# A change to a kernel

A Trainium2 kernel in Tile for eight cores. Each change is traced through the code before it is run; then its result is given, and at the end why.

## The inputs

From the reference program:

~~~python
kernel_name = 'mk_macaron_d1_jaxref_r4_3ccc56'
~~~

The reference program's inputs, by name, type and shape, before any split over the cores:

~~~text
L0_attn_x: bfloat16 [8, 512, 256]
L0_attn_wq_w: bfloat16 [256, 256]
L0_attn_wk_w: bfloat16 [256, 256]
L0_attn_wv_w: bfloat16 [256, 256]
L0_attn_q_norm_w: bfloat16 [256]
L0_attn_k_norm_w: bfloat16 [256]
L0_attn_alpha_w: bfloat16 [1, 16384]
L0_attn_theta_w: bfloat16 [1, 16384]
L0_attn_eta_w: bfloat16 [1, 16384]
L0_attn_mem_w0: bfloat16 [512, 256]
L0_attn_mem_w1: bfloat16 [256, 512]
L0_attn_mem_ln_w: bfloat16 [256]
L0_ffn_router_w: bfloat16 [256, 8]
L0_ffn_router_b: bfloat16 [8]
L0_ffn_sw1: bfloat16 [256, 512]
L0_ffn_sb1: bfloat16 [512]
L0_ffn_sw2: bfloat16 [512, 256]
L0_ffn_sb2: bfloat16 [256]
L0_ffn_rw1: bfloat16 [8, 256, 512]
L0_ffn_rb1: bfloat16 [8, 512]
L0_ffn_rw2: bfloat16 [8, 512, 256]
L0_ffn_rb2: bfloat16 [8, 256]
~~~

## The kernel

This version passes the check below.

~~~python
from concourse import mybir
from concourse.masks import make_identity
BF = mybir.dt.bfloat16
F32 = mybir.dt.float32
I32 = mybir.dt.int32
ALU = mybir.AluOpType
ACT = mybir.ActivationFunctionType
AX = mybir.AxisListType.X
G8 = [list(range(8))]
AXES = ("core_a", "core_b", "hbm")
NCH = 8
MAGIC = 1585592812.0 + 30000.0
RP, RQ, RC = 3.335, 5.0016, 0.375
def input_shard_spec():
    return {
        "L0_attn_x": (AXES, None, None),
        "L0_attn_mem_w0": (AXES, None),
        "L0_attn_mem_w1": (None, AXES),
    }
def kernel(tc, ins, outs):
    nc = tc.nc
    out = outs[0]
    I = lambda n: ins["L0_" + n][:]
    V, S, P, T = nc.vector, nc.scalar, nc.gpsimd, nc.tensor
    with tc.sbuf_pool(name="const", bufs=1) as cp, tc.sbuf_pool(name="wk", bufs=1) as wk, \
            tc.sbuf_pool(name="wk2", bufs=2) as wk2, tc.sbuf_pool(name="sm", bufs=2) as sm, \
            tc.psum_pool(name="ps", bufs=1) as pp:
        UPT = ["hps", "ysum"]
        def ct(shape, dt, name):
            return cp.tile(shape, dt, name=name)
        X0 = ct([128, 4, 256], BF, "X0")
        nc.sync.dma_start(out=X0[:], in_=I("attn_x")[0].rearrange("(j p) d -> p j d", p=128))
        warm = ct([128, 1], F32, "warm")
        V.memset(warm[:], 0.0)
        S.activation(warm[:], warm[:], ACT.Gelu)
        rw = ct([128, 2, 8], BF, "rw")
        nc.sync.dma_start(out=rw[:], in_=I("ffn_router_w").rearrange("(k p) e -> p k e", p=128))
        rbr = ct([1, 8], BF, "rbr")
        nc.sync.dma_start(out=rbr[:], in_=I("ffn_router_b").unsqueeze(0))
        b1raw = ct([36, 128], BF, "b1raw")
        b2 = ct([9, 256], BF, "b2")
        nc.sync.dma_start(out=b1raw[0:32], in_=I("ffn_rb1").rearrange("e (m p) -> (e m) p", p=128))
        nc.sync.dma_start(out=b1raw[32:36], in_=I("ffn_sb1").rearrange("(m p) -> m p", p=128))
        nc.sync.dma_start(out=b2[0:8], in_=I("ffn_rb2"))
        nc.sync.dma_start(out=b2[8:9], in_=I("ffn_sb2").unsqueeze(0))
        w1 = [ct([128, 2, 512], BF, f"w1_{e}") for e in range(9)]
        w2 = [ct([128, 4, 256], BF, f"w2_{e}") for e in range(9)]
        wraw = {nm: ct([128, 2, 256], BF, f"w{nm}raw") for nm in ("q", "k", "v")}
        m0raw = ct([64, 256], BF, "m0raw")
        m1raw = ct([128, 2, 64], BF, "m1raw")
        aw = ct([128, 3, 256], BF, "aw")
        nraw = ct([1, 2, 256], BF, "nraw")
        lnraw = ct([2, 128], BF, "lnraw")
        def load_w(nm):
            nc.sync.dma_start(out=wraw[nm][:], in_=I(f"attn_w{nm}_w").rearrange("(k p) h -> p k h", p=128))
        for e in range(9):
            s1 = I("ffn_rw1")[e] if e < 8 else I("ffn_sw1")
            s2 = I("ffn_rw2")[e] if e < 8 else I("ffn_sw2")
            nc.sync.dma_start(out=w1[e][:], in_=s1.rearrange("(k p) h -> p k h", p=128))
            nc.sync.dma_start(out=w2[e][:], in_=s2.rearrange("(k p) h -> p k h", p=128))
            if e == 4:
                load_w("k")
                load_w("v")
            if e == 6:
                nc.sync.dma_start(out=nraw[:, 0, :], in_=I("attn_q_norm_w").unsqueeze(0))
                nc.sync.dma_start(out=nraw[:, 1, :], in_=I("attn_k_norm_w").unsqueeze(0))
                nc.sync.dma_start(out=lnraw[:], in_=I("attn_mem_ln_w").rearrange("(k p) -> k p", p=128))
                nc.sync.dma_start(out=m0raw[:], in_=I("attn_mem_w0"))
                nc.sync.dma_start(out=m1raw[:], in_=I("attn_mem_w1").rearrange("(k p) h -> p k h", p=128))
        for i, nm in enumerate(("alpha", "eta", "theta")):
            for h in range(2):
                nc.sync.dma_start(out=aw[64 * h:64 * h + 64, i, :], in_=I(f"attn_{nm}_w")[0].rearrange("(n d) -> n d", d=256))
        load_w("q")
        ident = ct([128, 128], BF, "ident")
        make_identity(nc, ident[:])
        onesD = ct([128, 128], BF, "onesD")
        V.memset(onesD[:], 1.0 / 256)
        onesf = ct([128, 128], F32, "onesf")
        V.memset(onesf[:], 1.0)
        ones1 = ct([1, 128], BF, "ones1")
        V.memset(ones1[:], 1.0)
        hm = ct([128, 2, 128], F32, "hm")
        V.memset(hm[:], 0.0)
        V.memset(hm[0:64, 0, :], 1.0)
        V.memset(hm[64:128, 1, :], 1.0)
        mhalf = ct([128, 1], F32, "mhalf")
        V.memset(mhalf[:], -0.5)
        phalf = ct([128, 1], F32, "phalf")
        V.memset(phalf[:], 0.5)
        def rsq(dst, src, scale, eps, n):
            tmp = sm.tile([128, n], F32, name=f"rsq{n}")
            V.tensor_scalar(out=tmp[:], in0=src, scalar1=scale, scalar2=eps, op0=ALU.mult, op1=ALU.add)
            P.tensor_tensor(out=dst, in0=tmp[:], in1=mhalf[:].broadcast_to((128, n)), op=ALU.pow)
        class Cyc:
            def __init__(self, tags):
                self.tags, self.i = tags, 0
            def __call__(self, shape, dt, name):
                self.i += 1
                return pp.tile(shape, dt, name=name, tag=self.tags[self.i % len(self.tags)])
        pro_up, pro_dn = Cyc(["bu0", "bu1", "hps", "ysum"]), Cyc(["bd", "yp0", "yp1", "misc"])
        def tp(dst, src, k, m, q=pro_dn):
            t_ = q([128, 512], BF, "tpp")
            T.transpose(t_[0:m, 0:k], src, ident[0:k, 0:k])
            V.tensor_copy(dst, t_[0:m, 0:k])
        b1 = ct([128, 36], F32, "b1")
        wT = {nm: ct([128, 2, 256], BF, f"w{nm}T") for nm in ("q", "k", "v")}
        lnM = ct([128, 2], F32, "lnM0")
        nbc = ct([128, 2, 256], F32, "nbc")
        Wb = wk2.tile([128, 512], BF, name="Wb")
        M = wk2.tile([128, 512], F32, name="M")
        def prep_w(nm):
            for a in range(2):
                t_ = pro_dn([128, 256], BF, "tpp")
                for b in range(2):
                    T.transpose(t_[:, 128 * b:128 * b + 128], wraw[nm][:, b, 128 * a:128 * a + 128], ident[:])
                V.tensor_copy(wT[nm][:, a, :], t_[:])
        def prep_misc():
            tp(lnM[:], lnraw[:], 2, 128)
            nps = pro_dn([128, 512], F32, "nps")
            T.matmul(nps[:], lhsT=ones1[:], rhs=nraw[:].rearrange("o a d -> o (a d)"), start=True, stop=True)
            V.tensor_copy(nbc[:].rearrange("p a d -> p (a d)"), nps[:])
        def prep_mem():
            for k in range(2):
                tp(Wb[:, 64 * k:64 * k + 64], m0raw[:, 128 * k:128 * k + 128], 64, 128)
                dupw = sm.tile([128, 2, 64], BF, name="dupw")
                P.tensor_copy(dupw[:], m1raw[:, k, :].unsqueeze(1).broadcast_to((128, 2, 64)))
                tp(Wb[:, 256 + 128 * k:384 + 128 * k], dupw[:].rearrange("p a b -> p (a b)"), 128, 128)
            P.tensor_copy(Wb[:, 128:256], m1raw[:].rearrange("p a b -> p (a b)"))
            P.tensor_copy(M[:], Wb[:])
        xTs = ct([128, 4, 2, 128], BF, "xTs")
        wE = [ct([128, 9], F32, f"wE{j}") for j in range(4)]
        def ln_a(X):
            st = sm.tile([128, 6], F32, name="st")
            V.bn_stats(out=st[:], in_=X)
            mv = sm.tile([128, 2], F32, name="mv")
            V.bn_aggr(out=mv[:], in_=st[:])
            rstd = sm.tile([128, 1], F32, name="rstd")
            rsq(rstd[:], mv[:, 1:2], 1.0, 1e-5, 1)
            return mv, rstd
        def ln_b(X, mv, rstd):
            nmr = sm.tile([128, 1], F32, name="nmr")
            V.scalar_tensor_tensor(out=nmr[:], in0=mv[:, 0:1], scalar=-1.0, in1=rstd[:], op0=ALU.mult, op1=ALU.mult)
            hi = sm.tile([128, 256], BF, name="hi")
            V.tensor_scalar(out=hi[:], in0=X, scalar1=rstd[:], scalar2=nmr[:], op0=ALU.mult, op1=ALU.add)
            return nmr, hi
        def pre(j, X, acc, up, dn):
            mv, rstd = ln_a(X)
            yield
            nmr, hi = ln_b(X, mv, rstd)
            xf = wk.tile([128, 256], F32, name="xf")
            P.tensor_scalar(out=xf[:], in0=X, scalar1=rstd[:], scalar2=nmr[:], op0=ALU.mult, op1=ALU.add)
            lo = wk.tile([128, 256], BF, name="lo")
            P.tensor_tensor(out=lo[:], in0=xf[:], in1=hi[:], op=ALU.subtract)
            yield
            tp_ = up([128, 4, 128], BF, "tpx")
            for k in range(2):
                T.transpose(tp_[:, k, :], hi[:, 128 * k:128 * k + 128], ident[:])
            S.copy(xTs[:, j], tp_[:, 0:2])
            yield
            tp_ = up([128, 4, 128], BF, "tpx")
            for k in range(2):
                T.transpose(tp_[:, 2 + k, :], lo[:, 128 * k:128 * k + 128], ident[:])
            xl = wk.tile([128, 2, 128], BF, name="xl")
            V.tensor_copy(xl[:], tp_[:, 2:4])
            yield
            lgp = dn([128, 8], F32, "lgp")
            for k in range(2):
                T.matmul(lgp[:], lhsT=xTs[:, j, k, :], rhs=rw[:, k, :], start=(k == 0), stop=False)
            for k in range(2):
                T.matmul(lgp[:], lhsT=xl[:, k, :], rhs=rw[:, k, :], start=False, stop=False)
            T.matmul(lgp[:], lhsT=ones1[:], rhs=rbr[:], start=False, stop=True)
            yield
            lg = sm.tile([128, 8], F32, name="lg")
            V.tensor_copy(lg[:], lgp[:])
            mx = sm.tile([128, 8], F32, name="mx")
            V.max(out=mx[:], in_=lg[:])
            d = sm.tile([128, 8], F32, name="d")
            V.tensor_scalar(out=d[:], in0=lg[:], scalar1=mx[:, 0:1], scalar2=None, op0=ALU.subtract)
            yield
            th = sm.tile([128, 8], F32, name="th")
            S.activation(th[:], d[:], ACT.Tanh, scale=0.5)
            yield
            den = sm.tile([128, 8], F32, name="den")
            V.tensor_scalar(out=den[:], in0=th[:], scalar1=-1.0, scalar2=1.0, op0=ALU.mult, op1=ALU.add)
            V.reciprocal(den[:], den[:])
            ex = sm.tile([128, 8], F32, name="ex")
            V.scalar_tensor_tensor(out=ex[:], in0=th[:], scalar=1.0, in1=den[:], op0=ALU.add, op1=ALU.mult)
            sme = sm.tile([128, 1], F32, name="sme")
            V.reduce_sum(out=sme[:], in_=ex[:], axis=AX)
            V.tensor_scalar(out=sme[:], in0=sme[:], scalar1=2.0, scalar2=None, op0=ALU.mult)
            V.reciprocal(sme[:], sme[:])
            V.scalar_tensor_tensor(out=ex[:], in0=lg[:], scalar=mx[:, 1:2], in1=ex[:], op0=ALU.is_ge, op1=ALU.mult)
            w = wE[j]
            V.memset(w[:, 8:9], 0.5)
            V.tensor_scalar(out=w[:, 0:8], in0=ex[:], scalar1=sme[:], scalar2=None, op0=ALU.mult)
            wb = sm.tile([128, 9], BF, name="wb")
            V.tensor_copy(wb[:], w[:])
            yield
            wTp = dn([128, 128], BF, "wTp")
            T.transpose(wTp[0:9, :], wb[:], ident[:])
            wTs = sm.tile([9, 128], BF, name="wTs")
            V.tensor_copy(wTs[:], wTp[0:9, :])
            yield
            bp = dn([128, 256], F32, "bp")
            T.matmul(bp[:], lhsT=wTs[:], rhs=b2[:], start=True, stop=True)
            V.tensor_tensor(out=acc, in0=bp[:], in1=X, op=ALU.add)
            yield
        def up_u(j, e, up, tag):
            u_ = up([128, 4, 128], F32, "up")
            for m in range(4):
                for k in range(2):
                    T.matmul(u_[:, m, :], lhsT=w1[e][:, k, 128 * m:128 * m + 128], rhs=xTs[:, j, k, :], start=(k == 0), stop=(k == 1))
            h1 = wk2.tile([128, 4, 128], BF, name="h1", tag=tag)
            for m in range(4):
                S.activation(h1[:, m, :], u_[:, m, :], ACT.Gelu, bias=b1[:, 4 * e + m:4 * e + m + 1])
            return h1
        def dn_u(e, h1, dn):
            d_ = dn([128, 256], F32, "dn")
            for m in range(4):
                T.matmul(d_[:], lhsT=h1[:, m, :], rhs=w2[e][:, m, :], start=(m == 0), stop=(m == 3))
            return d_
        def acc_u(j, e, d_, acc, fin):
            V.scalar_tensor_tensor(out=(fin if e == 8 else acc), in0=d_[:], scalar=wE[j][:, e:e + 1], in1=acc, op0=ALU.mult, op1=ALU.add)
        def experts(j, acc, fin, up, dn, tag="h1"):
            h1 = up_u(j, 0, up, tag)
            for e in range(9):
                yield "P"
                hn = up_u(j, e + 1, up, tag) if e < 8 else None
                d_ = dn_u(e, h1, dn)
                h1 = hn
                yield "D"
                acc_u(j, e, d_, acc, fin)
        def run(g):
            for _ in g:
                pass
        nrm_all = [ct([128, 8, 1], F32, f"nrm{t}") for t in range(NCH)]
        dln_all = [ct([128, 8, 2], F32, f"dln{t}") for t in range(NCH)]
        kk_all = [ct([128, 2048], BF, f"kka{t}") for t in range(NCH)]
        kT_all = [t_[:, 0:1024].rearrange("p (k R n) -> p k R n", k=2, R=8) for t_ in kk_all]
        ktm_all = [t_[:, 1024:2048].rearrange("p (b d) -> p b d", b=4) for t_ in kk_all]
        yr = [ct([128, 8, 128], BF, f"yr{t}") for t in range(2)]
        dyT_all = [ct([128, 2, 8, 64], BF, f"dyTa{t}") for t in range(2)]
        dytm_all = [ct([128, 4, 256], BF, f"dytma{t}") for t in range(2)]
        sc_all = [ct([128, 8, 4], F32, f"sc_all{j}") for j in range(4)]
        fW0 = ct([128, 2, 8, 64], BF, "fW0")
        fW1 = ct([128, 4, 256], BF, "fW1")
        fX = [kk_all[j][:].rearrange("p (R d) -> p R d", R=8) for j in range(4)]
        shared = [t_[:] for t_ in nrm_all + dln_all + kk_all + yr + dyT_all + dytm_all + sc_all + [fW0, fW1]]
        X1 = ct([128, 4, 256], F32, "X1")
        ktm = ct([128, 4, 256], BF, "ktm")
        kTo = ct([128, 8, 2, 64], BF, "kTo")
        VK = ct([128, 8, 2, 64], F32, "VK")
        qtm = ct([128, 4, 256], F32, "qtm")
        qT = ct([128, 4, 2, 128], BF, "qT")
        xn2Ts = ct([128, 4, 2, 128], BF, "xn2Ts")
        beta = ct([128, 8], F32, "beta")
        eta = ct([128, 8], F32, "eta")
        cth = ct([128, 8], F32, "cth")
        with tc.collective(replica_groups=G8, shared_outs=shared, sems=70) as cc:
            semi = [0]
            def bc(dst, src, acq, **kw):
                s_ = cc.sems[semi[0]]
                semi[0] += 1
                n = cc.remote_dma_broadcast_einops(dst, src, remote_sem=s_, **kw)
                cc.wait_inc(s_, n, acquire=[acq])
            def rms_a(nm, j, dn):
                ps = dn([128, 256], F32, "pj")
                for k in range(2):
                    T.matmul(ps[:], lhsT=xn2Ts[:, j, k, :], rhs=wT[nm][:, k, :], start=(k == 0), stop=(k == 1))
                th = wk.tile([128, 256], F32, name="pth")
                S.activation(th[:], ps[:], ACT.Tanh, scale=0.5)
                return ps, th
            def rms_b(ps, th):
                u = sm.tile([128, 256], F32, name="pu_")
                V.scalar_tensor_tensor(out=u[:], in0=th[:], scalar=1.0, in1=ps[:], op0=ALU.add, op1=ALU.mult)
                return u
            def rms_c(u):
                ms = sm.tile([128, 1], F32, name="ms")
                jk = wk.tile([128, 256], BF, name="junk")
                S.activation(jk[:], u[:], ACT.Square, accum_out=ms[:])
                return ms
            def rms_d(ms):
                r = sm.tile([128, 1], F32, name="pr")
                rsq(r[:], ms[:], 1.0 / 256, 4e-6, 1)
                return r
            def rms_e(widx, r, u, dst):
                V.scalar_tensor_tensor(out=dst, in0=u[:], scalar=r[:], in1=nbc[:, widx, :], op0=ALU.mult, op1=ALU.mult)
            def kv_block(j, up, dn):
                X = X1[:, j, :]
                mv, rstd = ln_a(X)
                yield "XD"
                nmr, hi = ln_b(X, mv, rstd)
                yield "P"
                tp_ = up([128, 2, 128], BF, "tpx2")
                for k in range(2):
                    T.transpose(tp_[:, k, :], hi[:, 128 * k:128 * k + 128], ident[:])
                S.copy(xn2Ts[:, j], tp_[:])
                yield "D"
                dots = sm.tile([128, 3], F32, name="dots")
                for i in range(3):
                    junk = sm.tile([128, 256], BF, name="junk2")
                    V.scalar_tensor_tensor(out=junk[:], in0=hi[:], scalar=1.0, in1=aw[:, i, :], op0=ALU.mult, op1=ALU.mult, accum_out=dots[:, i:i + 1])
                yield "P"
                ps, th = rms_a("k", j, dn)
                yield "XD"
                u = rms_b(ps, th)
                yield "P"
                ms = rms_c(u)
                kps = up([128, 512], F32, "kps")
                dps = kps[:, 256:262].rearrange("p (a b) -> p a b", b=3)
                for h in range(2):
                    T.matmul(dps[:, h, :], lhsT=hm[:, h, :], rhs=dots[:], start=True, stop=True)
                ps = kps[:, 0:256].rearrange("p (a b) -> p a b", b=128)
                for k in range(2):
                    for kk in range(2):
                        T.matmul(ps[:, k, :], lhsT=wT["v"][:, kk, 128 * k:128 * k + 128], rhs=xn2Ts[:, j, kk, :], start=(kk == 0), stop=(kk == 1))
                th = wk.tile([128, 2, 128], F32, name="vth")
                S.activation(th[:], ps, ACT.Tanh, scale=0.5)
                yield "XD"
                r = rms_d(ms)
                sc = sm.tile([128, 2, 3], F32, name="sc")
                V.tensor_copy(sc[:], dps)
                scs = sm.tile([128, 2, 2], F32, name="scs")
                V.tensor_copy(scs[:], sc[:, :, 0:2])
                bc(sc_all[j][:], scs[:].rearrange("p h i -> p (h i)"), sc_all[j][:], repeat="R p f -> S p R f")
                vv = wk.tile([128, 2, 128], F32, name="vv")
                V.scalar_tensor_tensor(out=vv[:], in0=th[:], scalar=1.0, in1=ps, op0=ALU.add, op1=ALU.mult)
                yield "XD"
                rms_e(1, r, u, ktm[:, j, :])
                for h in range(2):
                    t = 2 * j + h
                    bc(ktm_all[t], ktm[64 * h:64 * h + 64, j, :], ktm_all[t], repeat="R (a b) f -> S (R a) b f", sizes=dict(b=4))
                yield "P"
                t_ = up([128, 2, 128], BF, "tpk")
                for k in range(2):
                    T.transpose(t_[:, k, :], ktm[:, j, 128 * k:128 * k + 128], ident[:])
                S.copy(kTo[:, 2 * j:2 * j + 2].rearrange("p c k n -> p k c n"), t_[:].rearrange("p k (c n) -> p k c n", n=64))
                yield "XD"
                for h in range(2):
                    t = 2 * j + h
                    bc(kT_all[t], kTo[:, t], kT_all[t], repeat="R p k f -> S p k R f")
                for k in range(2):
                    V.scalar_tensor_tensor(out=VK[:, 2 * j:2 * j + 2, k, :], in0=vv[:, k, :].rearrange("p (c n) -> p c n", n=64), scalar=0.5, in1=kTo[:, 2 * j:2 * j + 2, k, :], op0=ALU.mult, op1=ALU.subtract)
                be = sm.tile([128, 4], F32, name="be")
                V.reduce_sum(out=be[:], in_=sc_all[j][:].rearrange("p R c -> p c R"), axis=AX)
                yield "P"
                tht = sm.tile([128, 4], F32, name="tht")
                S.activation(tht[:], be[:], ACT.Tanh, scale=0.5 / 8)
                tht2 = sm.tile([128, 2], F32, name="tht2")
                S.activation(tht2[:], sc[:, :, 2], ACT.Tanh, scale=0.5)
                yield "XD"
                tv = tht[:].rearrange("p (h i) -> p i h", i=2)
                V.tensor_scalar(out=beta[:, 2 * j:2 * j + 2], in0=tv[:, 0], scalar1=-0.5, scalar2=0.5, op0=ALU.mult, op1=ALU.add)
                V.tensor_scalar(out=eta[:, 2 * j:2 * j + 2], in0=tv[:, 1], scalar1=0.5, scalar2=0.5, op0=ALU.mult, op1=ALU.add)
                c0 = 0.5 * 0.01 * 2.0 / 131072.0
                V.tensor_scalar(out=cth[:, 2 * j:2 * j + 2], in0=tht2[:], scalar1=c0, scalar2=c0, op0=ALU.mult, op1=ALU.add)
            def q_block(j, up, dn):
                ps, th = rms_a("q", j, dn)
                yield "XD"
                u = rms_b(ps, th)
                yield "P"
                ms = rms_c(u)
                yield "XD"
                r = rms_d(ms)
                yield "XD"
                rms_e(0, r, u, qtm[:, j, :])
                qb = sm.tile([128, 256], BF, name="qb")
                V.tensor_copy(qb[:], qtm[:, j, :])
                P.tensor_tensor(out=qtm[:, j, :], in0=qtm[:, j, :], in1=X1[:, j, :], op=ALU.add)
                yield "P"
                t_ = up([128, 2, 128], BF, "tpq")
                for k in range(2):
                    T.transpose(t_[:, k, :], qb[:, 128 * k:128 * k + 128], ident[:])
                S.copy(qT[:, j], t_[:])
            class Thread:
                def __init__(self, gens):
                    self.gens, self.i, self.kind = gens, 0, None
                    self.win = -1
                    self.fresh()
                def fresh(self):
                    if self.i < len(self.gens):
                        self.g, self.kind, self.need = self.gens[self.i]
                    else:
                        self.g, self.kind, self.need = None, None, None
                def ready(self, cls=None):
                    if self.g is None or (self.need is not None and not done[self.need]):
                        return False
                    if "X" in self.kind and self.win == cur[0]:
                        return False
                    return cls is None or cls in self.kind
                def step(self):
                    self.win = cur[0]
                    try:
                        self.kind = next(self.g)
                        self.need = None
                    except StopIteration:
                        done[self.i_name()] = True
                        self.i += 1
                        self.fresh()
                def i_name(self):
                    return self.names[self.i]
            done = {}
            cur = [0]
            def window():
                cur[0] += 1
            def thread(items):
                for n, _, _, _ in items:
                    done.setdefault(n, False)
                th_ = Thread.__new__(Thread)
                th_.names = [n for n, _, _, _ in items]
                Thread.__init__(th_, [(g, k, need) for _, g, k, need in items])
                return th_
            def pump(th_, cls=None, n=1):
                for _ in range(n):
                    if not th_.ready(cls):
                        return
                    th_.step()
            def finish(name, *ths):
                while not done[name]:
                    window()
                    for th_ in ths:
                        if not done[name]:
                            pump(th_)
            bg_up, bg_dn, bg_k = Cyc(["bu0"]), Cyc(["bd"]), Cyc(["bu1"])
            def blk(j):
                return X1[:, j, :]
            man = tc.manual_schedule()
            man.__enter__()
            pres = [pre(j, X0[:, j, :], blk(j), pro_up, pro_dn) for j in range(4)]
            tp(b1[:], b1raw[:], 36, 128)
            def chain(gs):
                for g in gs:
                    yield from g
            plist = chain(pres[2:])
            E0 = experts(0, blk(0), blk(0), pro_up, pro_dn, "h1")
            E1 = experts(1, blk(1), blk(1), pro_up, pro_dn, "h1b")
            for i in range(3):
                next(pres[0])
                next(pres[1])
            next(E0)
            for i in range(9):
                next(pres[0], None)
                next(pres[1], None)
            next(E1)
            K0, K1 = kv_block(0, pro_up, pro_dn), kv_block(1, pro_up, pro_dn)
            for e in range(9):
                next(E0, None)
                next(plist, None)
                next(E0, None)
                next(E1, None)
                next(plist, None)
                next(E1, None)
                if e == 5:
                    prep_w("k")
                if e == 6:
                    prep_w("v")
                if e == 7:
                    prep_misc()
                if e == 8:
                    prep_mem()
            for g in (E0, E1, plist):
                next(K0, None)
                run(g)
            next(K0, None)
            for _ in K0:
                next(K1, None)
            run(K1)
            prep_w("q")
            Et = thread([("f2", experts(2, blk(2), blk(2), bg_up, bg_dn), "P", None), ("f3", experts(3, blk(3), blk(3), bg_up, bg_dn), "P", None)])
            Kt = thread([("q0", q_block(0, bg_k, bg_k), "P", None), ("k2", kv_block(2, bg_k, bg_k), "D", "f2"), ("q1", q_block(1, bg_k, bg_k), "P", None),
                         ("q2", q_block(2, bg_k, bg_k), "P", None), ("k3", kv_block(3, bg_k, bg_k), "D", "f3"),
                         ("q3", q_block(3, bg_k, bg_k), "P", None)])
            epsr = ct([2, 64], BF, "epsr")
            ones2b = ct([2, 128], BF, "ones2b")
            V.memset(ones2b[:], 1.0)
            eh = 1e-6
            import struct
            bits = struct.unpack("<I", struct.pack("<f", eh))[0]
            hi_ = struct.unpack("<f", struct.pack("<I", bits & 0xFFFF0000))[0]
            V.memset(epsr[:], eh - hi_)
            V.memset(epsr[0:1], hi_)
            E = None
            Sx = lnS = None
            clip = None
            HAs = hps = None
            def b2_(a):
                return a.unsqueeze(1).broadcast_to((128, 2, 64))
            def st64(n):
                return wk.tile([128, 64], F32, name=n)
            for t in range(NCH):
                be_ = beta[:, t:t + 1]
                et_ = eta[:, t:t + 1]
                ct_ = cth[:, t:t + 1]
                last = t == NCH - 1
                kTt = kT_all[t]
                if t == 0:
                    hps = pp.tile([128, 512], F32, name="hps", tag="hps")
                    for h in range(2):
                        for k in range(2):
                            T.matmul(hps[64 * h:64 * h + 64, 0:256], lhsT=Wb[:, 64 * k:64 * k + 64], rhs=kTt[:, k, 4 * h:4 * h + 4, :].rearrange("p b n -> p (b n)"), start=(k == 0), stop=(k == 1))
                    Hc = hps[:, 0:256]
                else:
                    Hs = wk2.tile([128, 256], F32, name="Hs")
                    V.scalar_tensor_tensor(out=Hs[:], in0=hgp[:], scalar=clip[:], in1=HAs[:], op0=ALU.mult, op1=ALU.add)
                    Hc = Hs[:]
                    Wn = wk2.tile([128, 512], BF, name="Wb")
                    V.scalar_tensor_tensor(out=Wn[:, 256:512], in0=gp[:, 256:512], scalar=clip[:], in1=A[:, 256:512], op0=ALU.mult, op1=ALU.add)
                tT = wk2.tile([128, 256], F32, name="tT")
                S.activation(tT[:], Hc, ACT.Tanh, scale=0.5)
                uT = wk2.tile([128, 256], BF, name="uT")
                V.scalar_tensor_tensor(out=uT[:], in0=tT[:], scalar=1.0, in1=Hc, op0=ALU.add, op1=ALU.mult)
                W1T = Wb if t == 0 else Wn
                ysend = wk2.tile([128, 8, 2, 64], BF, name="ysend")
                yps = []
                for h in range(2):
                    yp = pp.tile([128, 2, 256], F32, name=f"yp{h}", tag=f"yp{h}")
                    yps.append(yp)
                    for k in range(2):
                        T.matmul(yp[:, k, :], lhsT=W1T[64 * h:64 * h + 64, 256 + 128 * k:384 + 128 * k], rhs=uT[64 * h:64 * h + 64, :], start=True, stop=True)
                if t > 0:
                    cG = wk2.tile([128, 512], F32, name="cG")
                    S.activation(cG[:, 0:256], gp[:, 0:256], ACT.Copy, scale=clip[:])
                for h in range(2):
                    o_ = ysend[:, 4 * h:4 * h + 4].rearrange("p b k n -> p k b n")
                    i_ = yps[h][:].rearrange("p k (b n) -> p k b n", n=64)
                    if h == 0:
                        S.mul(o_, i_, 0.5)
                        if t > 0:
                            S.activation(cG[:, 256:512], gp[:, 256:512], ACT.Copy, scale=clip[:])
                    else:
                        V.tensor_scalar(out=o_, in0=i_, scalar1=0.5, scalar2=None, op0=ALU.mult)
                bc(yr[t % 2][:], ysend[:].rearrange("p b k n -> p b (k n)"), yr[t % 2][:], rearrange="R p S f -> S p R f")
                if t > 0:
                    V.tensor_tensor(out=Wn[:, 0:256], in0=A[:, 0:256], in1=cG[:, 0:256], op=ALU.add)
                    lnN = sm.tile([128, 2], F32, name="lnN")
                    V.scalar_tensor_tensor(out=lnN[:], in0=red[:], scalar=clip[:], in1=lnA[:], op0=ALU.mult, op1=ALU.add)
                    lnSn = sm.tile([128, 2], F32, name="lnSn")
                    if E is None:
                        V.tensor_scalar(out=lnSn[:], in0=red[:], scalar1=clip[:], scalar2=None, op0=ALU.mult)
                    else:
                        V.scalar_tensor_tensor(out=lnSn[:], in0=red[:], scalar=clip[:], in1=lnE[:], op0=ALU.mult, op1=ALU.add)
                    lnS, Wb, lnM = lnSn, Wn, lnN
                hps2 = pp.tile([128, 512], F32, name="hps2", tag="hps")
                Hp = hps2[:, 0:256]
                kv = kTt.rearrange("p k R (a b) -> p k b (R a)", b=4)
                for b in range(4):
                    for k in range(2):
                        T.matmul(hps2[:, 64 * b:64 * b + 64], lhsT=kv[:, k, b], rhs=Wb[:, 64 * k:64 * k + 64], start=(k == 0), stop=(k == 1))
                sps = pp.tile([128, 512], F32, name="sps", tag="misc")
                sps3 = pp.tile([128, 512], F32, name="sps3", tag="yp1")
                S1, S2, S3 = sps[:, 0:64], sps3[:, 64:128], sps3[:, 0:64]
                T.matmul(S1, lhsT=ones2b[:], rhs=epsr[:], start=True, stop=False)
                t2 = wk2.tile([128, 256], F32, name="t2")
                S.activation(t2[:], Hp, ACT.Tanh, scale=0.5)
                Hsb = wk2.tile([128, 256], F32, name="Hsb")
                S.copy(Hsb[:], Hp)
                cln = sm.tile([128, 2], F32, name="cln")
                V.tensor_scalar(out=cln[:], in0=lnM[:], scalar1=ct_, scalar2=None, op0=ALU.mult)
                L2 = sm.tile([128, 2], F32, name="L2")
                V.tensor_tensor(out=L2[:], in0=cln[:], in1=lnM[:], op=ALU.mult)
                ncln = sm.tile([128, 2], F32, name="ncln")
                V.tensor_scalar(out=ncln[:], in0=cln[:], scalar1=-1.0, scalar2=None, op0=ALU.mult)
                LA = wk.tile([128, 2, 64], F32, name="LA")
                L2b = wk.tile([128, 2, 128], BF, name="L2b")
                cVK = wk.tile([128, 2, 64], F32, name="cVK")
                for k in range(2):
                    V.tensor_scalar(out=LA[:, k, :], in0=VK[:, t, k, :], scalar1=cln[:, k:k + 1], scalar2=None, op0=ALU.mult)
                    S.activation(L2b[:, k, :], onesD[:], ACT.Copy, scale=L2[:, k:k + 1])
                if t > 0:
                    Mn = wk2.tile([128, 512], F32, name="M")
                    P.tensor_tensor(out=Mn[:], in0=A[:], in1=cG[:], op=ALU.add)
                    if E is None:
                        Sn = cG
                    else:
                        Sn = wk2.tile([128, 512], F32, name="Sn")
                        P.tensor_tensor(out=Sn[:], in0=E[:], in1=cG[:], op=ALU.add)
                    Sx, M = Sn, Mn
                window()
                pump(Et, 'D')
                sg = wk2.tile([128, 256], F32, name="sg")
                V.tensor_scalar(out=sg[:], in0=t2[:], scalar1=0.5, scalar2=0.5, op0=ALU.mult, op1=ALU.add)
                htm = wk2.tile([128, 4, 2, 64], BF, name="htm")
                sgv = sg[:].rearrange("p (b n) -> p b n", n=64)
                Hpv = Hsb[:].rearrange("p (b n) -> p b n", n=64)
                V.tensor_tensor(out=htm[:, :, 0, :], in0=sgv, in1=Hpv, op=ALU.mult)
                pump(Kt, None, 2)
                ysum = pp.tile([128, 512], F32, name="ysum", tag="ysum")
                for r_ in range(8):
                    T.matmul(ysum[:, 0:128], lhsT=ident[:], rhs=yr[t % 2][:, r_, :], start=(r_ == 0), stop=(r_ == 7))
                yv = ysum[:, 0:128].rearrange("p (k n) -> p k n", k=2)
                y2 = wk.tile([128, 2, 64], BF, name="y2")
                S.activation(y2[:], yv, ACT.Square)
                lay = wk.tile([128, 2, 64], BF, name="lay")
                V.tensor_tensor(out=lay[:], in0=LA[:], in1=yv, op=ALU.mult)
                T.matmul(S1, lhsT=onesD[:], rhs=y2[:, 0, :], start=False, stop=False)
                T.matmul(S1, lhsT=onesD[:], rhs=y2[:, 1, :], start=False, stop=True)
                for k in range(2):
                    T.matmul(S2, lhsT=L2b[:, k, :], rhs=y2[:, k, :], start=(k == 0), stop=(k == 1))
                for k in range(2):
                    T.matmul(S3, lhsT=onesD[:], rhs=lay[:, k, :], start=(k == 0), stop=(k == 1))
                L2y = wk.tile([128, 2, 64], F32, name="L2y")
                for k in range(2):
                    S.activation(L2y[:, k, :], yv[:, k, :], ACT.Copy, scale=L2[:, k:k + 1])
                S.activation(cVK[:], VK[:, t], ACT.Copy, scale=ct_)
                window()
                pump(Et, "P")
                pump(Kt, "P")
                z0, q1, q2, q3, r = map(st64, ("z0", "q1", "q2", "q3", "r"))
                V.tensor_scalar(out=z0[:].bitcast(I32), in0=S1.bitcast(I32), scalar1=-0.5, scalar2=MAGIC, op0=ALU.mult, op1=ALU.add)
                V.tensor_tensor(out=q1[:], in0=z0[:], in1=z0[:], op=ALU.mult)
                V.scalar_tensor_tensor(out=q2[:], in0=q1[:], scalar=-1.0 / (RC * RC), in1=S1, op0=ALU.mult, op1=ALU.mult)
                V.scalar_tensor_tensor(out=q3[:], in0=q2[:], scalar=RP, in1=q2[:], op0=ALU.add, op1=ALU.mult)
                V.scalar_tensor_tensor(out=r[:], in0=q3[:], scalar=RQ, in1=z0[:], op0=ALU.add, op1=ALU.mult)
                p_, r2, q_, r3, t_ = map(st64, ("p_", "r2", "q_", "r3", "t_"))
                u1 = wk.tile([128, 2, 64], F32, name="u1")
                u2 = wk.tile([128, 2, 64], F32, name="u2")
                V.tensor_tensor(out=p_[:], in0=r[:], in1=S2, op=ALU.mult)
                V.tensor_tensor(out=r2[:], in0=r[:], in1=r[:], op=ALU.mult)
                P.tensor_tensor(out=u2[:], in0=LA[:], in1=b2_(r[:]), op=ALU.mult)
                V.tensor_tensor(out=q_[:], in0=p_[:], in1=S3, op=ALU.subtract)
                V.tensor_tensor(out=r3[:], in0=r2[:], in1=r[:], op=ALU.mult)
                V.tensor_tensor(out=u1[:], in0=L2y[:], in1=b2_(r2[:]), op=ALU.mult)
                V.tensor_tensor(out=t_[:], in0=q_[:], in1=r3[:], op=ALU.mult)
                V.tensor_tensor(out=u1[:], in0=u2[:], in1=u1[:], op=ALU.subtract)
                v_ = wk.tile([128, 2, 64], F32, name="v_")
                V.tensor_tensor(out=v_[:], in0=b2_(t_[:]), in1=yv, op=ALU.mult)
                dyT = wk.tile([128, 2, 64], BF, name="dyT")
                V.tensor_tensor(out=dyT[:], in0=v_[:], in1=u1[:], op=ALU.add)
                dva, dma = dyT_all[t % 2], dytm_all[t % 2]
                bc(dva[:], dyT[:], dva[:], repeat="R p k f -> S p k R f")
                tpd = pp.tile([128, 512], BF, name="tpd", tag="misc")
                for k in range(2):
                    T.transpose(tpd[0:64, 128 * k:128 * k + 128], dyT[:, k, :], ident[:])
                dytm = wk.tile([64, 256], BF, name="dytm")
                S.copy(dytm[:], tpd[0:64, 0:256])
                bc(dma[:], dytm[:], dma[:], repeat="R (a b) f -> S (R a) b f", sizes=dict(b=4))
                a_ = wk2.tile([128, 4, 64], F32, name="a_")
                V.scalar_tensor_tensor(out=a_[:], in0=sgv, scalar=1.0, in1=htm[:, :, 0, :], op0=ALU.subtract, op1=ALU.mult)
                ds = wk2.tile([128, 4, 64], F32, name="ds")
                P.tensor_tensor(out=ds[:], in0=sgv, in1=a_[:], op=ALU.subtract)
                P.tensor_copy(htm[:, :, 1, :], htm[:, :, 0, :])
                window()
                pump(Et, "D")
                pump(Et, "P")
                pump(Kt, None, 2)
                yh = wk.tile([128, 2, 64], F32, name="yh")
                V.tensor_tensor(out=yh[:], in0=b2_(r[:]), in1=yv, op=ALU.mult)
                dsend = sm.tile([128, 2], F32, name="dsend")
                e1 = wk.tile([128, 2, 64], F32, name="e1")
                for k in range(2):
                    V.scalar_tensor_tensor(out=e1[:, k, :], in0=yh[:, k, :], scalar=ncln[:, k:k + 1], in1=cVK[:, k, :], op0=ALU.mult, op1=ALU.add)
                for k in range(2):
                    e2 = wk.tile([128, 64], F32, name="e2")
                    V.scalar_tensor_tensor(out=e2[:], in0=e1[:, k, :], scalar=1.0, in1=yh[:, k, :], op0=ALU.mult, op1=ALU.mult, accum_out=dsend[:, k:k + 1])
                bc(dln_all[t][:], dsend[:], dln_all[t][:], repeat="R p f -> S p R f")
                if t > 0:
                    E = wk.tile([128, 512], F32, name="E")
                    S.activation(E[:], Sx[:], ACT.Copy, scale=et_)
                dhp = pp.tile([128, 2, 256], F32, name="dhp", tag="yp0")
                dh = dhp[:, 0, :].rearrange("p (b n) -> p b n", n=64)
                dv = dva[:].rearrange("p k R (a b) -> p k b (R a)", b=4)
                for b in range(4):
                    for k in range(2):
                        T.matmul(dh[:, b, :], lhsT=dv[:, k, b], rhs=Wb[:, 128 + 64 * k:192 + 64 * k], start=(k == 0), stop=(k == 1))
                dH = wk2.tile([128, 4, 64], BF, name="dH")
                V.tensor_tensor(out=dH[:], in0=dh, in1=ds[:], op=ALU.mult)
                gp = pp.tile([128, 512], F32, name="gp", tag="ysum")
                nsend = sm.tile([128, 1], F32, name="nsend")
                jk = wk2.tile([128, 256], BF, name="gjunk")
                for k in range(2):
                    for b in range(4):
                        T.matmul(gp[:, 128 + 64 * k:192 + 64 * k], lhsT=dma[:, b, 128 * k:128 * k + 128], rhs=htm[:, b, 0, :], start=(b == 0), stop=(b == 3))
                for k in range(2):
                    for b in range(4):
                        T.matmul(gp[:, 64 * k:64 * k + 64], lhsT=ktm_all[t][:, b, 128 * k:128 * k + 128], rhs=dH[:, b, :], start=(b == 0), stop=(b == 3))
                S.activation(jk[:], gp[:, 0:256], ACT.Square, accum_out=nsend[:])
                bc(nrm_all[t][:], nsend[:], nrm_all[t][:], repeat="R p f -> S p R f")
                red = sm.tile([128, 2], F32, name="red")
                V.reduce_sum(out=red[:], in_=dln_all[t][:].rearrange("p R c -> p c R"), axis=AX)
                dq = sm.tile([128, 1], F32, name="dq")
                dqj = sm.tile([128, 2], F32, name="dqj")
                V.scalar_tensor_tensor(out=dqj[:], in0=red[:], scalar=1.0, in1=red[:], op0=ALU.mult, op1=ALU.mult, accum_out=dq[:])
                A = wk2.tile([128, 512], F32, name="A")
                if t == 0:
                    S.activation(A[:], M[:], ACT.Copy, scale=be_)
                else:
                    V.scalar_tensor_tensor(out=A[:], in0=M[:], scalar=be_, in1=E[:], op0=ALU.mult, op1=ALU.add)
                if not last:
                    Gb = wk2.tile([128, 128], BF, name="Gb")
                    S.copy(Gb[:], gp[:, 0:128])
                tps = pp.tile([128, 32], F32, name="tps", tag="misc")
                T.matmul(tps[:, 8:9], lhsT=onesf[:], rhs=dq[:], start=True, stop=True)
                if not last:
                    if t in (3, 5):
                        finish("k%d" % (t // 2 + 1), Kt, Et)
                    kTn = kT_all[t + 1]
                    hps = pp.tile([128, 512], F32, name="hps", tag="hps")
                    def hmm(src, dst):
                        for h in range(2):
                            for k in range(2):
                                T.matmul(dst[64 * h:64 * h + 64, :], lhsT=src[:, 64 * k:64 * k + 64], rhs=kTn[:, k, 4 * h:4 * h + 4, :].rearrange("p b n -> p (b n)"), start=(k == 0), stop=(k == 1))
                if not last:
                    Ab = wk2.tile([128, 128], BF, name="Ab")
                    V.tensor_copy(Ab[:], A[:, 0:128])
                    hmm(Ab, hps[:, 0:256])
                    HAs = wk2.tile([128, 256], F32, name="HAs")
                    S.copy(HAs[:], hps[:, 0:256])
                if not last:
                    hgp = pp.tile([128, 256], F32, name="hgp", tag="yp1")
                    hmm(Gb, hgp[:])
                T.matmul(tps[:, 0:8], lhsT=onesf[:], rhs=nrm_all[t][:].rearrange("p R c -> p (R c)"), start=True, stop=True)
                for b in range(4):
                    T.matmul(gp[:, 256:512], lhsT=htm[:, b].rearrange("p a n -> p (a n)"), rhs=dma[:, b, :], start=(b == 0), stop=(b == 3))
                lnA = sm.tile([128, 2], F32, name="lnA")
                if t == 0:
                    E = lnE = None
                    V.tensor_scalar(out=lnA[:], in0=lnM[:], scalar1=be_, scalar2=None, op0=ALU.mult)
                else:
                    lnE = sm.tile([128, 2], F32, name="lnE")
                    V.tensor_scalar(out=lnE[:], in0=lnS[:], scalar1=et_, scalar2=None, op0=ALU.mult)
                    V.scalar_tensor_tensor(out=lnA[:], in0=lnM[:], scalar=be_, in1=lnE[:], op0=ALU.mult, op1=ALU.add)
                window()
                pump(Et, "D")
                pump(Et, "P")
                pump(Kt, "P")
                tot = sm.tile([128, 1], F32, name="tot")
                V.reduce_sum(out=tot[:], in_=tps[:, 0:9], axis=AX)
                P.tensor_tensor(out=tot[:], in0=tot[:], in1=phalf[:], op=ALU.pow)
                V.tensor_scalar(out=tot[:], in0=tot[:], scalar1=1e-6, scalar2=1.0, op0=ALU.add, op1=ALU.max)
                clip = sm.tile([128, 1], F32, name="clip")
                V.reciprocal(clip[:], tot[:])
            finish("q3", Kt, Et)
            Wn = wk2.tile([128, 512], BF, name="Wb")
            V.scalar_tensor_tensor(out=Wn[:], in0=gp[:], scalar=clip[:], in1=A[:], op0=ALU.mult, op1=ALU.add)
            lnN = sm.tile([128, 2], F32, name="lnN")
            V.scalar_tensor_tensor(out=lnN[:], in0=red[:], scalar=clip[:], in1=lnA[:], op0=ALU.mult, op1=ALU.add)
            Wb, lnM = Wn, lnN
            bc(fW0[:], Wb[:, 0:128].rearrange("p (k n) -> p k n", k=2), fW0[:], repeat="R p k f -> S p k R f")
            bc(fW1[:], Wb[0:64, 256:512], fW1[:], repeat="R (a b) f -> S (R a) b f", sizes=dict(b=4))
            lnd = wk.tile([128, 2, 128], F32, name="lnd")
            lnp = pp.tile([128, 512], F32, name="lnp", tag="misc")
            for k in range(2):
                V.tensor_scalar(out=lnd[:, k, :], in0=ident[:], scalar1=lnM[:, k:k + 1], scalar2=None, op0=ALU.mult)
                T.matmul(lnp[:, 128 * k:128 * k + 128], lhsT=onesf[:], rhs=lnd[:, k, :], start=True, stop=True)
            lnb = wk.tile([128, 256], F32, name="lnb")
            V.tensor_copy(lnb[:], lnp[:, 0:256])
            w0v = fW0[:].rearrange("p k R (a b) -> p k b (R a)", b=4)
            t_up, t_dn = Cyc(["bu0", "bu1"]), Cyc(["bd", "yp1"])
            r_ps = [Cyc(["misc", "ysum"]), Cyc(["hps", "yp0"])]
            X2 = qtm
            def read(j, r_ps):
                hp = r_ps([128, 4, 128], F32, "hq")
                for b in range(4):
                    for k in range(2):
                        T.matmul(hp[:, b, :], lhsT=w0v[:, k, b], rhs=qT[:, j, k, :], start=(k == 0), stop=(k == 1))
                th = wk2.tile([128, 4, 128], F32, name="qth")
                S.activation(th[:], hp[:], ACT.Tanh, scale=0.5)
                yield
                uq = wk2.tile([128, 4, 128], BF, name="uq")
                V.scalar_tensor_tensor(out=uq[:], in0=th[:], scalar=1.0, in1=hp[:], op0=ALU.add, op1=ALU.mult)
                yq = r_ps([128, 256], F32, "yq")
                for b in range(4):
                    T.matmul(yq[:], lhsT=uq[:, b, :], rhs=fW1[:, b, :], start=(b == 0), stop=(b == 3))
                yield
                jk = wk.tile([128, 256], BF, name="junk")
                ms = sm.tile([128, 1], F32, name="ms")
                S.activation(jk[:], yq[:], ACT.Square, accum_out=ms[:])
                yield
                ysb = X1[:, j, :]
                V.tensor_tensor(out=ysb, in0=yq[:], in1=lnb[:], op=ALU.mult)
                yield
                rq = rms_d(ms)
                yield
                V.scalar_tensor_tensor(out=X2[:, j, :], in0=ysb, scalar=rq[:], in1=qtm[:, j, :], op0=ALU.mult, op1=ALU.add)
                yield
                yield from pre(j, X2[:, j, :], blk(j), r_ps, r_ps)
            rd = [read(j, r_ps[j % 2]) for j in range(4)]
            for i in range(9):
                next(rd[0])
                if i > 0:
                    next(rd[1])
            for j in range(4):
                xo = sm.tile([128, 256], BF, name="xo")
                Eg = experts(j, blk(j), xo[:], t_up, t_dn)
                for i, kind in enumerate(Eg):
                    if i == 0 and j == 0:
                        for _ in range(10):
                            next(rd[0], None)
                            next(rd[1], None)
                    if kind == "D":
                        if j == 0:
                            next(rd[2], None)
                            next(rd[2], None)
                        elif j < 3:
                            next(rd[3], None)
                if j in (0, 2):
                    run(rd[j])
                if j == 1:
                    run(rd[2])
                if j == 2:
                    run(rd[3])
                bc(fX[j], xo[:], fX[j], repeat="R p f -> S p R f")
                nc.sync.dma_start(out=out[:, 128 * j:128 * j + 128, :].rearrange("R p d -> p R d"), in_=fX[j])
            man.__exit__(None, None, None)
~~~

## The check

Each version is built for the chip and then run in the instruction-level simulator with its race detector on. The run must end, and the outputs must be finite and agree with the reference within bounds. A version can fail by a data race, a semaphore race, a deadlock, NaN or inf, wrong values, a read of memory that it has not written, or a refusal by the build. The simulator fills memory that was never written with NaN and refuses most reads of bytes that still belong to an earlier tile. Tile gives a tile its slot at its first write; tiles of one tag take their slots in the order in which the code first writes them, while other ready work may be reordered; a deadlock over slots is found when the kernel is built. The race detector takes semaphore waits and drains, with what follows from them, as order. Queue order serves between TensorE's matmuls and transposes, except in the row-tile case below; on another engine it does not order a compute instruction's write after an earlier compute instruction's read, whatever the distance. It also counts as data races, when nothing orders them, two engines on one PSUM bank and 32-partition quadrant, reads included; two matmuls from different row tiles of one tiling mode into one bank and quadrant; and two Pool instructions in which different Q7 cores both read or both write the same 16 partitions, the cores being counted from each operand's start partition. A wait on an engine's compute instruction covers its earlier compute instructions. Most reads of SBUF or PSUM bytes last written under another tensor's name are refused, padding included.

## Change 1, to the kernel above

~~~diff
--- before.py
+++ after.py
@@ -97,7 +97,8 @@
             def __call__(self, shape, dt, name):
                 self.i += 1
                 return pp.tile(shape, dt, name=name, tag=self.tags[self.i % len(self.tags)])
-        pro_up, pro_dn = Cyc(["bu0", "bu1", "hps", "ysum"]), Cyc(["bd", "yp0", "yp1", "misc"])
+        pro_up, pro_dn = Cyc(["bu0", "bu1", "hps"]), Cyc(["bd", "yp1", "ysum"])
+        k0_ps, k1_ps = Cyc(["misc"]), Cyc(["yp0"])
         def tp(dst, src, k, m, q=pro_dn):
             t_ = q([128, 512], BF, "tpp")
             T.transpose(t_[0:m, 0:k], src, ident[0:k, 0:k])
@@ -442,7 +443,7 @@
                 next(pres[0], None)
                 next(pres[1], None)
             next(E1)
-            K0, K1 = kv_block(0, pro_up, pro_dn), kv_block(1, pro_up, pro_dn)
+            K0, K1 = kv_block(0, k0_ps, k0_ps), kv_block(1, k1_ps, k1_ps)
             for e in range(9):
                 next(E0, None)
                 next(plist, None)
@@ -462,13 +463,19 @@
                 next(K0, None)
                 run(g)
             next(K0, None)
+            E2 = experts(2, blk(2), blk(2), pro_up, pro_dn, "h1")
+            next(E2)
             for _ in K0:
+                next(E2, None)
                 next(K1, None)
-            run(K1)
+                next(E2, None)
+            for _ in K1:
+                next(E2, None)
+            run(E2)
             prep_w("q")
-            Et = thread([("f2", experts(2, blk(2), blk(2), bg_up, bg_dn), "P", None), ("f3", experts(3, blk(3), blk(3), bg_up, bg_dn), "P", None)])
-            Kt = thread([("q0", q_block(0, bg_k, bg_k), "P", None), ("k2", kv_block(2, bg_k, bg_k), "D", "f2"), ("q1", q_block(1, bg_k, bg_k), "P", None),
-                         ("q2", q_block(2, bg_k, bg_k), "P", None), ("k3", kv_block(3, bg_k, bg_k), "D", "f3"),
+            Et = thread([("f3", experts(3, blk(3), blk(3), bg_up, bg_dn), "P", None)])
+            Kt = thread([("k2", kv_block(2, bg_k, bg_k), "D", None), ("q0", q_block(0, bg_k, bg_k), "P", None), ("k3", kv_block(3, bg_k, bg_k), "D", "f3"), ("q1", q_block(1, bg_k, bg_k), "P", None),
+                         ("q2", q_block(2, bg_k, bg_k), "P", None),
                          ("q3", q_block(3, bg_k, bg_k), "P", None)])
             epsr = ct([2, 64], BF, "epsr")
             ones2b = ct([2, 128], BF, "ones2b")
@@ -722,7 +729,7 @@
                 window()
                 pump(Et, "D")
                 pump(Et, "P")
-                pump(Kt, "P")
+                pump(Kt, None, 2)
                 tot = sm.tile([128, 1], F32, name="tot")
                 V.reduce_sum(out=tot[:], in_=tps[:, 0:9], axis=AX)
                 P.tensor_tensor(out=tot[:], in0=tot[:], in1=phalf[:], op=ALU.pow)
@@ -777,28 +784,42 @@
             rd = [read(j, r_ps[j % 2]) for j in range(4)]
             for i in range(9):
                 next(rd[0])
-                if i > 0:
+                if i > 1:
                     next(rd[1])
             for j in range(4):
                 xo = sm.tile([128, 256], BF, name="xo")
-                Eg = experts(j, blk(j), xo[:], t_up, t_dn)
-                for i, kind in enumerate(Eg):
-                    if i == 0 and j == 0:
-                        for _ in range(10):
+                X, fin = blk(j), xo[:]
+                h1 = up_u(j, 0, t_up, "h1")
+                pend = []
+                for e in range(9):
+                    hn = up_u(j, e + 1, t_up, "h1") if e < 8 else None
+                    if j == 0 and e < 2:
+                        for _ in range(2):
                             next(rd[0], None)
                             next(rd[1], None)
-                    if kind == "D":
-                        if j == 0:
-                            next(rd[2], None)
-                            next(rd[2], None)
-                        elif j < 3:
-                            next(rd[3], None)
-                if j in (0, 2):
-                    run(rd[j])
-                if j == 1:
-                    run(rd[2])
-                if j == 2:
-                    run(rd[3])
+                    if j == 0 and e == 2:
+                        for _ in range(6):
+                            next(rd[0], None)
+                            next(rd[1], None)
+                    if e > 2 or j > 0:
+                        while pend:
+                            acc_u(j, *pend.pop(0), X, fin)
+                    elif e == 2:
+                        acc_u(j, *pend.pop(0), X, fin)
+                    pend.append((e, dn_u(e, h1, t_dn)))
+                    h1 = hn
+                    if j == 0 and e > 2:
+                        next(rd[1], None)
+                    if j < 2:
+                        next(rd[2], None)
+                    if 0 < j < 3:
+                        next(rd[3], None)
+                while pend:
+                    acc_u(j, *pend.pop(0), X, fin)
+                if j == 0:
+                    run(rd[1])
+                if j > 0 and j < 3:
+                    run(rd[j + 1])
                 bc(fX[j], xo[:], fX[j], repeat="R p f -> S p R f")
                 nc.sync.dma_start(out=out[:, 128 * j:128 * j + 128, :].rearrange("R p d -> p R d"), in_=fX[j])
             man.__exit__(None, None, None)
~~~

### Trace

1. Hunks in order.
 - Hunk 1: `pro_up` loses `ysum`. `pro_dn` becomes `bd, yp1, ysum`. `k0_ps` is `misc` alone and `k1_ps` is `yp0` alone.
 - Hunk 2: K0 and K1 draw all their PSUM from those single banks.
 - Hunk 3: `E2` (expert block 2, tag `h1`) is woven between K0 and K1. `Et` keeps only `f3`. `Kt` is reordered to k2, q0, k3, q1, q2, q3.
 - Hunk 4: the last pump of each `t` becomes `pump(Kt, None, 2)`.
 - Hunk 5: the tail loop is rewritten. `rd[1]` starts one trip later, the experts are written out with a `pend` list, and `rd[2]`/`rd[3]` are stepped once per expert. Tags touched are `bu0,bu1` (up), `bd,yp1` (down), `misc,ysum` (rd 0 and 2) and `hps,yp0` (rd 1 and 3).

2. Prologue banks. The names bu0, bu1, hps, bd, yp1, ysum, misc, yp0 make eight one-bank tags, the eight PSUM banks. Does a live `pro_dn` tile meet its own tag again? `pres[0]` and `pres[1]` each hold `lgp` for one step: two live of three tags. In the e loop, a `d_` is open across one `plist` step, or one `lgp` across one `d_`. Again two of three, closed by `V.tensor_copy(lg[:], lgp[:])` and `acc_u`.

3. K0 on `misc` alone. Tiles in order are `tpx2` (read by `S.copy` in its step), `pj` (tanh in its step, `rms_b` in the next), `kps` (made in step 7, last read at `vv` in step 8) and `tpk` (step 10). Each one's last reader is written before the next one's first write. K1 on `yp0` has the same order, so one bank is enough for each.

4. E2 woven in. K0 has 12 yields, 4 of them consumed, so the `for _ in K0` loop has 8 trips. E2 takes 1 + 16 nexts and needs 19 to end; the K1 loop offers 4 more, with a `None` default. `h1` has two slots. E0 ended before E2 began, and `up_u(e+2)` reuses the slot whose `dn_u(e)` is already written. `xTs[:, 2]`, `wE[2]` and `blk(2)` come from `plist`, which was run out earlier by `run(g)`. `pro_dn` belongs to E2 alone here.

5. Threads. Can k2 start with need `None`? Its `X1[:, 2, :]` is final, because `run(E2)` precedes. At t=3 `finish` waits for k2 and at t=5 for k3. k3 needs f3, which `pump(th_)` on Et advances once per window. q2 and q3 follow k2 and k3 in the list, so `xn2Ts` is written first. The sum of `bc` calls is 4·5 + 8·5 + 2 + 4 = 66, under 70. Hunk 4 only moves Kt steps earlier, and they use `bu1`, which the main loop does not use.

6. Tail, counting the steps of `read`: 1 `hp` and tanh; 2 `uq` and `yq`; 3 Square; 4 `ysb`; 5 `rq`; 6 `X2`; then `pre`: 7 `ln_a`; 8 `lo`; 9 `xTs`; 10 `xl`; 11 `lgp`; 12 `lg`; 13 tanh; 14 `wb`; 15 `wTp`; 16 `bp` and `acc`. The first loop takes rd[0] to 9 and rd[1] to 7. `up_u(0, 0, ...)` reads `xTs[:, 0]`, which exists by step 9.

7. Bank sequence of `Cyc(["misc", "ysum"])`, shared by rd[0] and rd[2]. `self.i += 1` comes first, so draw 1 is `ysum`; odd draws are `ysum`, even ones `misc`. rd[0] draws hp 1, yq 2, tpx 3 in the first loop.
 - e=0: rd[0] goes to 11, drawing tpx 4 (`misc`) and lgp 5 (`ysum`). Then `next(rd[2], None)` draws hp 6 (`misc`). tpx 4 was read by the `xl` copy, so it is free.
 - e=1: rd[0] goes to 13 and step 12 reads lgp. Then rd[2] does step 2: it reads hp 6 and draws yq 7 (`ysum`), free of lgp.
 - e=2: `for _ in range(6)` takes rd[0] through 14, then 15, which draws wTp 8 (`misc`, free after `uq`), then 16, which draws bp 9 (`ysum`).

8. Is yq 7 released when bp 9 is first written? Its readers are `S.activation(jk[:], yq[:], ACT.Square, ...)` in rd[2] step 3 and `V.tensor_tensor(out=ysb, in0=yq[:], in1=lnb[:], op=ALU.mult)` in step 4. rd[2] stands at step 2; its next call is at the end of e=2 and step 4 comes at the end of e=3. Both readers are therefore written after bp.

9. Following the wait. The `bp` matmul needs the single `ysum` slot, so it waits for the VectorE read of yq. VectorE's next instruction on this path is `V.tensor_tensor(out=acc, in0=bp[:], in1=X, op=ALU.add)`, written before rd[2]'s `ysb` product, and it waits for `bp`. The Trainium skill gives VectorE's queue as strict FIFO. If the written order is kept, the `ysb` product cannot pass the add. That closes a cycle: bp → yq release → `ysb` on VectorE → add of bp.

10. Could the scheduler lift rd[2] steps 3 and 4 ahead? They depend on nothing from bp, so free reordering would break the cycle. The region is inside `man = tc.manual_schedule()`, entered before the prologue and left at the end, and the whole hand interleaving relies on that order. How it is implemented is not printed. In the old tail, rd[0] ran out (ten nexts after nine) before rd[2] began, so this overlap is new.

11. Remaining places. `pend` holds at most two `d_` tiles (e=0 in `yp1`, e=1 in `bd`). At e=2 one is popped before the third draw, `yp1`. From e=3 both are drained before a new draw. The first `acc_u(0, ...)` comes after rd[0]'s step 16, so `acc` is written first. rd[1] reaches 15 at e=2 and ends at `run(rd[1])`. For j=1, rd[3] starts on `hps,yp0` after rd[1] has ended. These hold.

12. Weighing. The prologue, threads and expert pipeline close. The overlap of rd[0]'s tail with rd[2]'s open `yq` on `ysum` puts a slot's release behind an instruction that needs that slot. Under the manual order this is a certain cycle, to be found when the kernel is built, ahead of any numerical result. The only doubt is whether the order is truly fixed. The forecast is a deadlock.

Verdict before the run: it deadlocks (chance of passing: 12 in 100).

### Result

The version deadlocked.

~~~text
concourse.bass_interp.DeadlockException: Deadlock detected!
Tile bp_3635 (needed by I-3636, InstMatmult from kernel.py::206) is waiting for a slot of tag 'ysum' of pool 'ps' (bufs=1); all of that tag's slots are held by yq_3590.
If the tiles on a line above must be live at the same time, raise bufs= for their tag or give some of them another tag.
Core 0, ins I-3637, InstTensorTensor from kernel.py::207 deadlocked waiting for instruction I-3636, InstMatmult from kernel.py::206 to complete in instruction I-3637
Core 0, ins I-3639, InstTensorScalarPtr from kernel.py::185 deadlocked waiting for instruction I-3637, InstTensorTensor from kernel.py::207 to start in instruction I-3639
Core 0, ins I-3640, InstReciprocal from kernel.py::186 deadlocked waiting for instruction I-3639, InstTensorScalarPtr from kernel.py::185 to complete in instruction I-3640
Core 0, ins I-3642, InstTensorScalarPtr from kernel.py::188 deadlocked waiting for instruction I-3640, InstReciprocal from kernel.py::186 to complete in instruction I-3642
Core 0, ins I-3644, InstTensorReduce from kernel.py::190 deadlocked waiting for instruction I-3642, InstTensorScalarPtr from kernel.py::188 to complete in instruction I-3644
Core 0, ins I-3645, InstTensorScalarPtr from kernel.py::191 deadlocked waiting for instruction I-3644, InstTensorReduce from kernel.py::190 to complete in instruction I-3645
Core 0, ins I-3646, InstReciprocal from kernel.py::192 deadlocked waiting for instruction I-3645, InstTensorScalarPtr from kernel.py::191 to complete in instruction I-3646
Core 0, ins I-3647, InstTensorScalarPtr from kernel.py::193 deadlocked waiting for instruction I-3644, InstTensorReduce from kernel.py::190 to complete in instruction I-3647
Core 0, ins I-3647, InstTensorScalarPtr from kernel.py::193 deadlocked waiting for instruction I-3642, InstTensorScalarPtr from kernel.py::188 to complete in instruction I-3647
Core 0, ins I-3647, InstTensorScalarPtr from /op
~~~

## Trying a fix

Steps 7 to 9 found it: bp_3635 is rd[0]'s `bp`, needed by I-3636 (line 206), yq_3590 is rd[2]'s unread `yq`, and I-3637 (line 207) is the add. A repair must start rd[2] only after rd[0] ends. The message is cut after I-3647.

~~~diff
--- before.py
+++ after.py
@@ -811,5 +811,5 @@
                     if j == 0 and e > 2:
                         next(rd[1], None)
-                    if j < 2:
+                    if j == 1 or (j == 0 and e > 1):
                         next(rd[2], None)
                     if 0 < j < 3:
~~~

rd[0] and rd[1] now end inside e=2, before rd[2] draws anything, so each PSUM ring serves one generator at a time. rd[2] gets 7 calls in j=0 and 9 in j=1, and `run(rd[2])` ends it before j=2. It then leads rd[3] by seven steps, so the single `lo` and `xl` slots do not overlap. A race in the rewoven prologue, hidden until now, is the remaining risk. Chance of passing: 86 in 100.

The patched version passed the check.

The run bears out the cause and the forecast, and no hidden prologue race showed; the patched version was not run on a chip. The patch cures the fault, and gives up the overlap of rd[2]'s first two steps with rd[0]'s tail. "A repair must start rd[2] only after rd[0] ends" is too strong: stepping rd[2] through its `ysb` product before rd[0]'s `bp` would free the slot too.

## Why change 1 failed

What decides it comes from the code and the message: a one-buffer slot is freed only when its tile's readers have run, and under `tc.manual_schedule()` a reader cannot run ahead of an earlier instruction on its own engine. The tile that waits for the slot is first written by a TensorE matmul; the add of `bp` on VectorE waits for that matmul, and the `ysb` product stands behind the add. That last link is read from the code, since the printed part of the message does not reach the product. Before the change, the ten steps at `if i == 0 and j == 0:` ended rd[0] before the first `next(rd[2], None)`, so the shared ring served one generator at a time.

On a chip. The build stops while the instructions are being ordered, so no program exists and nothing reaches a chip.

The trace in hindsight. The forecast was right, and by the true cause; steps 7 to 9 decided it. Step 11 is false in "rd[1] reaches 15 at e=2 and ends at `run(rd[1])`": the calls are 7+2+2+6=17, so rd[1] passes step 16 and ends within e=2. This does not touch the finding. Step 10 rested on the unprinted behaviour of `tc.manual_schedule`; the result settles that the written order was not relaxed enough to lift rd[2]'s product ahead of the add. The trace named no second fault, and the patched version showed none.

To carry over. When two generators share a rotation of single-buffer PSUM tags and a change lets the second start before the first ends, number the draws in call order and look for readers of a tile that are written after its tag's next first write. Such a reader deadlocks if it needs anything that depends on that write, or if under `tc.manual_schedule()` it stands on its engine behind anything that does; writing every reader earlier is enough to rule this out, but is not always required.
